# A change to a kernel

A Trainium2 kernel in Tile for eight cores. Each change is traced through the code before it is run; then its result is given, and at the end why.

## The inputs

From the reference program:

~~~python
kernel_name = 'mk_seq_postln_d1_jaxref_r8_73e5c8'
~~~

The reference program's inputs, by name, type and shape, before any split over the cores:

~~~text
L0_attn_x: bfloat16 [2, 1024, 256]
L0_attn_w_dkv: bfloat16 [256, 64]
L0_attn_w_kr: bfloat16 [256, 64]
L0_attn_w_uk: bfloat16 [64, 2048]
L0_attn_w_uv: bfloat16 [64, 2048]
L0_attn_w_dq: bfloat16 [256, 192]
L0_attn_w_qr: bfloat16 [192, 1024]
L0_attn_w_uq: bfloat16 [192, 2048]
L0_attn_w_o: bfloat16 [2048, 256]
L0_ffn_w1: bfloat16 [682, 256]
L0_ffn_w3: bfloat16 [682, 256]
L0_ffn_w2: bfloat16 [256, 682]
~~~

## The kernel

This version passes the check below.

~~~python
import numpy as np
import ml_dtypes
from contextlib import ExitStack
import concourse.bass as bass
import concourse.tile as tile
from concourse import mybir
BF = mybir.dt.bfloat16
HF = mybir.dt.float16
F32 = mybir.dt.float32
ACT = mybir.ActivationFunctionType
ALU = mybir.AluOpType
AX = mybir.AxisListType
S = 1024
D = 256
TOK = 256
HID = 682
HS = 86
SHIFT = 70.0
SCALE = float(1.0 / np.sqrt(np.float32(192.0)))
EPS = 1e-5
R_LO = float(np.exp(-80.0))
R_HI = float(np.exp(70.0))
BIAS = -SHIFT
ALL8 = ("core_a", "core_b", "hbm")
def input_shard_spec():
    return {
        "L0_attn_x": ("core_a", None, None),
        "L0_attn_w_uq": (None, ALL8),
        "L0_attn_w_uk": (None, ALL8),
        "L0_attn_w_uv": (None, ALL8),
        "L0_attn_w_o": (ALL8, None),
        "L0_ffn_w2": (ALL8, None),
    }
def _tables():
    inv = 1.0 / 10000.0 ** (np.arange(0, 64, 2, dtype=np.float32) / 64.0)
    ang = np.arange(S, dtype=np.float32)[:, None] * inv[None, :].astype(np.float32)
    cc = np.repeat(np.cos(ang).T, 2, axis=0)
    ss = np.repeat(np.sin(ang).T, 2, axis=0)
    ss[0::2] *= -1.0
    full = np.stack([np.concatenate([cc, cc]), np.concatenate([ss, ss])], axis=1)
    keys = np.concatenate([full[0:64, 0], full[0:64, 1]], axis=0)
    return np.ascontiguousarray(full).astype(np.float16), np.ascontiguousarray(keys).astype(np.float16)
def kernel(tc: tile.TileContext, ins: dict, outs: list) -> None:
    nc = tc.nc
    x = ins["L0_attn_x"]
    g = lambda n: ins["L0_attn_" + n]
    f = lambda n: ins["L0_ffn_" + n]
    out = outs[0]
    groups = [list(range(8))]
    full_np, keys_np = _tables()
    table = nc.inline_tensor(full_np, name="rope_tab")
    ktable = nc.inline_tensor(keys_np, name="rope_keys")
    eye_h = nc.inline_tensor(np.eye(128, dtype=np.float16), name="eye_h")
    eye_b = nc.inline_tensor(np.eye(128, dtype=ml_dtypes.bfloat16), name="eye_b")
    mk = np.ones((8, 128), np.float32)
    mk[7, 0:6] = 0.0
    mask_t = nc.inline_tensor(mk, name="mask_t")
    with ExitStack() as es:
        cp = es.enter_context(tc.sbuf_pool(name="const", bufs=1))
        wp = es.enter_context(tc.sbuf_pool(name="work", bufs=2))
        qp = es.enter_context(tc.sbuf_pool(name="qp", bufs=4))
        ppool = es.enter_context(tc.sbuf_pool(name="pt", bufs=5))
        psS = es.enter_context(tc.psum_pool(name="psS", bufs=2))
        psB = es.enter_context(tc.psum_pool(name="psB", bufs=1))
        xb = [cp.tile([128, 4, 256], BF, name=f"xb{i}") for i in range(2)]
        eyeb = cp.tile([128, 128], BF, name="eyeb")
        eyeh = cp.tile([128, 128], HF, name="eyeh")
        wuqs = cp.tile([96, 2, 256], BF, name="wuqs")
        wuks = cp.tile([64, 256], BF, name="wuks")
        wk = cp.tile([128, 2, 128], BF, name="wk")
        wdq = cp.tile([128, 2, 192], BF, name="wdq")
        kt = cp.tile([128, S], HF, name="kt")
        qt = cp.tile([128, 2, TOK], HF, name="qt")
        cols = ((0, 256), (256, 640), (640, 1024))
        wqr = [cp.tile([96, 2, hi - lo], BF, name=f"wqr{lo}") for lo, hi in cols]
        wqrs = [cp.tile([96, 2, hi - lo], BF, name=f"wqrs{lo}") for lo, hi in cols]
        wuvs = cp.tile([64, 256], BF, name="wuvs")
        wos = cp.tile([128, 2, 256], BF, name="wos")
        w13 = cp.tile([HS, 2, 256], BF, name="w13")
        w2s = cp.tile([32, 688], BF, name="w2s")
        xo = cp.tile([128, 2, 256], BF, name="xo")
        mask = cp.tile([128, 1], F32, name="mask")
        nc.sync.dma_start(out=xb[0][:], in_=x[0, 0:512].rearrange("(t p) d -> p t d", p=128))
        nc.scalar.dma_start(out=eyeb[:], in_=eye_b[:, :])
        nc.sync.dma_start(out=xb[1][:], in_=x[0, 512:1024].rearrange("(t p) d -> p t d", p=128))
        nc.scalar.dma_start(out=wuqs[:], in_=g("w_uq").rearrange("(r p) n -> p r n", p=96))
        nc.scalar.dma_start(out=wuks[:], in_=g("w_uk")[:, :])
        nc.sync.dma_start(out=wk[:, :, 0:64], in_=g("w_kr").rearrange("(c p) n -> p c n", p=128))
        nc.scalar.dma_start(out=wdq[:], in_=g("w_dq").rearrange("(c p) n -> p c n", p=128))
        nc.sync.dma_start(out=wk[:, :, 64:128], in_=g("w_dkv").rearrange("(c p) n -> p c n", p=128))
        nc.sync.dma_start(out=wqr[0][:], in_=g("w_qr")[:, 0:256].rearrange("(r p) n -> p r n", p=96))
        nc.sync.dma_start(out=kt[:, 0:512], in_=ktable[:, 0:512])
        nc.sync.dma_start(out=kt[:, 512:1024], in_=ktable[:, 512:1024])
        pid = nc.sync.partition_id()
        off = (pid % 4) * TOK
        nc.sync.dma_start(out=qt[:], in_=table[:, :, bass.ds(off, TOK)])
        hoff = nc.s_assert_within(pid * HS - (pid // 7) * 6, 0, HID - HS,
                                  skip_runtime_bounds_check_because="pid <= 7, and pid // 7 takes the last slice back to HID - HS")
        nc.sync.dma_start(out=wqr[1][:], in_=g("w_qr")[:, 256:640].rearrange("(r p) n -> p r n", p=96))
        nc.gpsimd.memset(w2s[:, 602:608], 0.0)
        for i, n in enumerate(("w1", "w3")):
            nc.sync.dma_start(out=w13[:, i, :], in_=f(n)[bass.ds(hoff, HS), :])
        nc.sync.dma_start(out=wqr[2][:], in_=g("w_qr")[:, 640:1024].rearrange("(r p) n -> p r n", p=96))
        nc.sync.dma_start(out=w2s[:, 0:602], in_=f("w2")[:, 0:602])
        nc.sync.dma_start(out=w2s[:, 608:688], in_=f("w2")[:, 602:682])
        nc.sync.dma_start(out=mask[:], in_=mask_t[bass.ds(pid, 1), :].rearrange("a p -> p a"))
        nc.sync.dma_start(out=wuvs[:], in_=g("w_uv")[:, :])
        nc.sync.dma_start(out=wos[:], in_=g("w_o").rearrange("(h p) n -> p h n", p=128))
        nc.sync.dma_start(out=eyeh[:], in_=eye_h[:, :])
        nc.sync.dma_start(out=xo[:], in_=x[0, bass.ds(off, TOK), :].rearrange("(t p) d -> p t d", p=128))
        mhalf = cp.tile([128, 1], F32, name="mhalf")
        nc.gpsimd.memset(mhalf[:], -0.5)
        ones = cp.tile([128, 128], F32, name="ones")
        nc.gpsimd.memset(ones[:], 1.0)
        z = cp.tile([128, 512], BF, name="z")
        nc.vector.memset(z[:], 0.0)
        warm = cp.tile([128, 1], F32, name="warm")
        nc.scalar.activation(warm[:], mhalf[:], ACT.Exp)
        es.enter_context(tc.manual_schedule(engines={mybir.EngineType.PE, mybir.EngineType.Activation, mybir.EngineType.DVE, mybir.EngineType.Pool}))
        def s_tile(dt=F32):
            return psS.tile([128, 2, 512], dt, name="ps_s")
        def bank(tag, shape, dt=F32):
            return psB.tile(shape, dt, name="ps_" + tag)
        def keep_warm(n, tag):
            zp = bank(tag, [128, 512])
            for _ in range(n):
                nc.tensor.matmul(zp[:], z[:, 0:128], z[:], start=True, stop=True)
        keep_warm(8, "C")
        pid_pe = nc.tensor.partition_id()
        off_pe = (pid_pe % 4) * TOK
        def swap(dst, src, eng):
            d = dst.rearrange("p (i two) -> p i two", two=2)
            v = src.rearrange("p (i two) -> p i two", two=2)
            for b in range(2):
                eng.tensor_copy(d[:, :, b], v[:, :, 1 - b])
        wks = cp.tile([128, 2, 128], BF, name="wks")
        for c in range(2):
            nc.gpsimd.tensor_copy(wks[:, c, 0:64], wk[:, c, 0:64])
            swap(wks[:, c, 64:128], wk[:, c, 0:64], nc.gpsimd)
        def swap_qr(i):
            for r in range(2):
                swap(wqrs[i][:, r], wqr[i][:, r], nc.gpsimd)
        swap_qr(0)
        wqk_all = cp.tile([96, 8, 256], HF, name="wqk_all")
        wvo_all = cp.tile([128, 8, 256], HF, name="wvo_all")
        wqk_own = cp.tile([96, 256], HF, name="wqk_own")
        tT = cp.tile([128, 512], BF, name="tT")
        xT = cp.tile([128, 2, S], BF, name="xT")
        def x_t(n):
            for c in range(2):
                p = s_tile(BF)[:, 0, :] if n == 0 else bank("AO"[c], [128, 512], BF)[:]
                for t in range(4):
                    nc.tensor.transpose(p[:, t * 128:(t + 1) * 128], xb[n][:, t, c * 128:(c + 1) * 128], eyeb[:])
                (nc.scalar.copy if c else nc.vector.tensor_copy)(xT[:, c, n * 512:(n + 1) * 512], p)
        x_t(0)
        p = bank("L", [128, 512], BF)
        for h in range(2):
            for r in range(2):
                nc.tensor.transpose(p[:, h * 192 + r * 96:h * 192 + r * 96 + 96], wuqs[:, r, h * 128:(h + 1) * 128], eyeb[0:96, 0:96])
        for h in range(2):
            nc.tensor.transpose(p[:, 384 + h * 64:448 + h * 64], wuks[:, h * 128:(h + 1) * 128], eyeb[0:64, 0:64])
        nc.vector.tensor_copy(tT[:], p[:])
        x_t(1)
        p = bank("L", [96, 2, 128])
        for h in range(2):
            for r in range(2):
                nc.tensor.matmul(p[:, r, h * 64:h * 64 + 64], tT[:, h * 192 + r * 96:h * 192 + r * 96 + 96],
                                 tT[:, 384 + h * 64:448 + h * 64], start=True, stop=True)
        nc.vector.tensor_copy(wqk_own[:], p[:].rearrange("p r n -> p (r n)"))
        with tc.collective(replica_groups=groups, shared_outs=[wqk_all[:]], sems=1) as cc:
            inc = cc.remote_dma_broadcast_einops(wqk_all[:], wqk_own[:], remote_sem=cc.sems[0], repeat="R p f -> S p R f")
            cc.wait_inc(cc.sems[0], inc, acquire=[wqk_all[:]])
        swap_qr(1)
        swap_qr(2)
        kn = cp.tile([128, S], HF, name="kn")
        pk = [s_tile()[:, 0, :] for _ in range(2)]
        for n in range(2):
            for c in range(2):
                nc.tensor.matmul(pk[n], wks[:, c, :], xT[:, c, n * 512:(n + 1) * 512], start=c == 0, stop=c == 1)
        ta = wp.tile([128, S], HF, name="kta")
        def rope_k(n):
            c = slice(n * 512, (n + 1) * 512)
            nc.vector.tensor_tensor(out=ta[:, c], in0=pk[n], in1=kt[:, c], op=ALU.mult)
            nc.vector.tensor_tensor(out=kn[0:64, c], in0=ta[0:64, c], in1=ta[64:128, c], op=ALU.add)
        rope_k(0)
        rope_k(1)
        cq = cp.tile([96, 2, TOK], HF, name="cq")
        pc = bank("A", [96, 2, 256])
        for m in range(2):
            for c in range(2):
                nc.tensor.matmul(pc[:, m, :], wdq[:, c, m * 96:m * 96 + 96], xT[:, c, bass.ds(off_pe, TOK)], start=c == 0, stop=c == 1)
        nc.scalar.copy(cq[:], pc[:])
        pl = [bank(t, [128, 512])[:] for t in "OC"]
        for n in range(2):
            for c in range(2):
                nc.tensor.matmul(pl[n], wk[:, c, :], xT[:, c, n * 512:(n + 1) * 512], start=c == 0, stop=c == 1)
            nc.scalar.copy(kn[64:128, n * 512:(n + 1) * 512], pl[n][64:128])
        v1 = cp.tile([128, 8, 65], HF, name="v1")
        nc.gpsimd.memset(v1[:, :, 64:65], 1.0)
        def values():
            pv = bank("C", [128, 8, 64])
            for t in range(8):
                for c in range(2):
                    nc.tensor.matmul(pv[:, t, :], xT[:, c, t * 128:(t + 1) * 128], wk[:, c, 64:128], start=c == 0, stop=c == 1)
            nc.scalar.copy(v1[:, :, 0:64], pv[:])
        qh = [cp.tile([128, 2, 2, 128], HF, name=f"qh{j}") for j in range(8)]
        def rope_q(j, tag="A"):
            part_j = 0 if j < 2 else 1 if j < 5 else 2
            lo = j * 128 - cols[part_j][0]
            ab = bank(tag, [128, 2, 256])
            for k, w in enumerate((wqr[part_j], wqrs[part_j])):
                for r in range(2):
                    nc.tensor.matmul(ab[:, k, :], w[:, r, lo:lo + 128], cq[:, r, :], start=r == 0, stop=r == 1)
            if j == 3:
                src = qp.tile([128, 2, 256], HF, name="qab")
                nc.scalar.copy(src[:], ab[:])
            else:
                src = ab
            tq = qp.tile([128, 2, 256], HF, name="qta")
            nc.vector.tensor_tensor(out=tq[:], in0=src[:], in1=qt[:], op=ALU.mult)
            for i in range(2):
                t = tq[i * 64:i * 64 + 64].rearrange("p k (b q) -> p k b q", b=2)
                (nc.vector if j < 2 else nc.gpsimd).tensor_tensor(out=qh[j][0:64, :, i, :], in0=t[:, 0], in1=t[:, 1], op=ALU.add)
        partners = {}
        def rope_mm(j, copy):
            part_j = 1 if j < 5 else 2
            lo = j * 128 - cols[part_j][0]
            a = bank("A", [128, 256])
            for r in range(2):
                nc.tensor.matmul(a[:], wqr[part_j][:, r, lo:lo + 128], cq[:, r, :], start=r == 0, stop=r == 1)
            ab = qp.tile([128, 2, 256], HF, name="qab")
            copy(ab[:, 0], a[:])
            for i in range(2):
                nc.sync.dma_start(out=ab[i::2, 1], in_=ab[1 - i::2, 0])
            partners[j] = ab
        def rope_fin(j):
            tq = qp.tile([128, 2, 256], HF, name="qta")
            nc.vector.tensor_tensor(out=tq[:], in0=partners[j][:], in1=qt[:], op=ALU.mult)
            for i in range(2):
                t = tq[i * 64:i * 64 + 64].rearrange("p k (b q) -> p k b q", b=2)
                (nc.vector if j in (4, 5, 6) else nc.gpsimd).tensor_tensor(out=qh[j][0:64, :, i, :], in0=t[:, 0], in1=t[:, 1], op=ALU.add)
        def lat_q(j, tag="L"):
            pq = bank(tag, [128, 2, 128])
            for r in range(2):
                nc.tensor.matmul(pq[:], wqk_all[:, j, r * 128:(r + 1) * 128], cq[:, r, :], start=r == 0, stop=r == 1)
            copy = nc.scalar.copy if j < 1 else nc.vector.tensor_copy
            for i in range(2):
                copy(qh[j][64:128, :, i, :], pq[i * 64:i * 64 + 64])
        olat = [cp.tile([128, 8, 2, 64], HF, name=f"olat{b}") for b in range(2)]
        rsum = cp.tile([128, 2, 8, 2], F32, name="rsum")
        pts, pos, accs, oTs = {}, {}, {}, {}
        def chunk(i):
            return i // 16, (i // 2) % 8, i % 2
        def scores(i):
            b, j, kh = chunk(i)
            ps = psS.tile([128, 4, 256], F32, name="ps_s")
            for kb in range(4):
                kk = (kh * 4 + kb) * 128
                nc.tensor.matmul(ps[:, kb, :], kn[:, kk:kk + 128], qh[j][:, b].rearrange("p i q -> p (i q)"), start=True, stop=True)
            pt = ppool.tile([128, 4, 2, 128], BF, name="ptile")
            nc.scalar.activation(pt[:].rearrange("p k i q -> p k (i q)"), ps[:], ACT.Exp, bias=BIAS, scale=SCALE)
            pts[i] = pt
        def pv(i):
            b, j, kh = chunk(i)
            if kh == 0:
                pos[0] = bank("A" if i == 30 else "O", [128, 2, 65])
            po = pos[0]
            pt = pts.pop(i)
            for u in range(2):
                for kb in range(4):
                    nc.tensor.matmul(po[:, u, :], pt[:, kb, u, :], v1[:, kh * 4 + kb, :], start=kh == 0 and kb == 0 and u == 0, stop=kh == 1 and kb == 3 and u == 1)
            if kh == 1:
                normalize(po, b, j)
        def normalize(po, b, j):
            l = rsum[:, b, j, :]
            nc.vector.reciprocal(l, po[:, :, 64])
            nc.vector.tensor_tensor(out=olat[b][:, j], in0=po[:, :, 0:64], in1=l.unsqueeze(2).to_broadcast([128, 2, 64]), op=ALU.mult)
        def o_t(b, js, tag):
            p = bank(tag, [128, len(js), 128], HF)
            for u, j in enumerate(js):
                nc.tensor.transpose(p[:, u, :], olat[b][:, j].rearrange("p h l -> p (h l)"), eyeh[:])
            oT = wp.tile([128, len(js), 128], HF, name=f"oT{len(js)}")
            nc.vector.tensor_copy(oT[:], p[:])
            for u, j in enumerate(js):
                oTs[b, j] = oT[:, u, :]
        def proj(b, js):
            if js[0] == 0:
                accs[b] = bank("C", [128, 256])
                nc.tensor.matmul(accs[b][:], eyeb[:], xo[:, b, :], start=True, stop=False)
            for j in js:
                nc.tensor.matmul(accs[b][:], oTs.pop((b, j)), wvo_all[:, j, :], start=False, stop=j == 7)
        sc = cp.tile([128, 8], F32, name="sc")
        neg = cp.tile([128, 3], F32, name="neg")
        part = cp.tile([128, 3], F32, name="part")
        part_all = cp.tile([128, 8, 3], F32, name="part_all")
        up_own = cp.tile([128, 344], BF, name="up_own")
        up_all = cp.tile([128, 8, 344], BF, name="up_all")
        dn_own = cp.tile([128, 192], BF, name="dn_own")
        dn_all = cp.tile([128, 8, 192], BF, name="dn_all")
        nc.gpsimd.memset(dn_own[:, 160:192], 0.0)
        w13T = cp.tile([128, 4, 768], BF, name="w13T")
        nc.gpsimd.memset(w13T[:, :, 688:768], 0.0)
        wuvT = cp.tile([128, 128], BF, name="wuvT")
        wvo_own = cp.tile([128, 256], HF, name="wvo_own")
        q13 = cp.tile([HS, 2, 256], BF, name="q13")
        q2 = cp.tile([32, 688], BF, name="q2")
        def gather(dst, src):
            with tc.collective(replica_groups=groups, shared_outs=[dst[:]], sems=1) as cc:
                inc = cc.remote_dma_broadcast_einops(dst[:], src[:], remote_sem=cc.sems[0], repeat="R p f -> S p R f")
                cc.wait_inc(cc.sems[0], inc, acquire=[dst[:]])
        nc.gpsimd.memset(part[:], 0.0)
        def abs_sum(i):
            src, n = ((w13[:, 0, :], HS), (w13[:, 1, :], HS), (w2s[:], 32))[i]
            with nc.allow_low_precision(reason="fp32 sums"):
                nc.vector.tensor_reduce(part[0:n, i:i + 1], src, axis=AX.X, op=ALU.add, apply_absolute_value=True)
            if i == 2:
                nc.gpsimd.tensor_scalar(out=part[:, 0:2], in0=part[:, 0:2], scalar1=mask[:, 0:1], scalar2=None, op0=ALU.mult)
                gather(part_all, part)
        def wvo_a():
            p = bank("C", [128, 128], BF)
            for h in range(2):
                nc.tensor.transpose(p[:, h * 64:h * 64 + 64], wuvs[:, h * 128:(h + 1) * 128], eyeb[0:64, 0:64])
            nc.vector.tensor_copy(wuvT[:], p[:])
        def wvo_b():
            p = bank("C", [128, 256])
            for h in range(2):
                nc.tensor.matmul(p[h * 64:h * 64 + 64, :], wuvT[:, h * 64:h * 64 + 64], wos[:, h, :], start=True, stop=True)
            nc.vector.tensor_copy(wvo_own[:], p[:])
            gather(wvo_all, wvo_own)
        tot = cp.tile([128, 3], F32, name="tot")
        def totals():
            nc.vector.tensor_reduce(tot[:], part_all[:].rearrange("p r k -> p k r"), axis=AX.X, op=ALU.add)
        def scales():
            p3 = bank("C", [128, 3])
            nc.tensor.matmul(p3[:], ones[:], tot[:], start=True, stop=True)
            nc.vector.tensor_scalar(out=sc[:, 0:3], in0=p3[:], scalar1=1.0 / (HID * D), scalar2=None, op0=ALU.mult)
            nc.vector.tensor_scalar(out=sc[:, 3:6], in0=sc[:, 0:3], scalar1=0.5, scalar2=None, op0=ALU.mult)
            nc.vector.tensor_scalar(out=neg[:], in0=sc[:, 0:3], scalar1=-0.5, scalar2=None, op0=ALU.mult)
            nc.vector.tensor_tensor(out=sc[:, 6:7], in0=sc[:, 0:1], in1=sc[:, 1:2], op=ALU.mult)
            nc.vector.tensor_tensor(out=sc[:, 6:7], in0=sc[:, 6:7], in1=sc[:, 5:6], op=ALU.mult)
        los = [cp.tile([128, n], BF, name=f"lo{i}") for i, n in enumerate((256, 256, 688))]
        his = [cp.tile([128, n], BF, name=f"hi{i}") for i, n in enumerate((256, 256, 688))]
        q_ops = ((w13[:, 0, :], q13[:, 0, :], HS), (w13[:, 1, :], q13[:, 1, :], HS), (w2s[:], q2[:], 32))
        def quant(i, step):
            src, dst, n = q_ops[i]
            lo, hi = los[i][0:n], his[i][0:n]
            if step == 0:
                nc.vector.tensor_scalar(out=lo, in0=src, scalar1=neg[0:n, i:i + 1], scalar2=None, op0=ALU.is_lt)
            elif step == 1:
                nc.vector.tensor_scalar(out=hi, in0=src, scalar1=sc[0:n, 3 + i:4 + i], scalar2=None, op0=ALU.is_gt)
            else:
                nc.vector.tensor_tensor(out=dst, in0=hi, in1=lo, op=ALU.subtract)
        def ffn_a():
            p = bank("L", [128, 4, HS], BF)
            for i in range(2):
                for c in range(2):
                    nc.tensor.transpose(p[:, c * 2 + i, :], q13[:, i, c * 128:(c + 1) * 128], eyeb[0:HS, 0:HS])
            nc.vector.tensor_copy(up_own[:], p[:].rearrange("p a b -> p (a b)"))
            gather(up_all, up_own)
            for a in range(4):
                nc.gpsimd.tensor_copy(w13T[:, a, 0:688].rearrange("p (r h) -> p r h", r=8), up_all[:, :, a * HS:(a + 1) * HS])
        def ffn_b():
            p = bank("L", [128, 6, 32], BF)
            for k in range(6):
                m = min(128, 688 - k * 128)
                nc.tensor.transpose(p[0:m, k, :], q2[:, k * 128:k * 128 + m], eyeb[0:32, 0:32])
            nc.vector.tensor_copy(dn_own[:, 0:160], p[:, 0:5, :].rearrange("p a b -> p (a b)"))
            nc.vector.tensor_copy(dn_own[0:48, 160:192], p[0:48, 5, :])
            gather(dn_all, dn_own)
        epsb = cp.tile([128, 1], F32, name="epsb")
        nc.gpsimd.memset(epsb[:], EPS)
        def act_table(func):
            junk = wp.tile([128, 1], F32, name="junk")
            nc.scalar.activation(junk[:], ones[:, 0:1], func)
        def ln_stats(src, on_act=False):
            st = wp.tile([128, 6], F32, name="st")
            mv = wp.tile([128, 2], F32, name="mv")
            nc.vector.bn_stats(st[:], src)
            nc.vector.bn_aggr(mv[:], st[:])
            rs = wp.tile([128, 1], F32, name="rs")
            if on_act:
                sd = wp.tile([128, 1], F32, name="sd")
                nc.scalar.activation(sd[:], mv[:, 1:2], ACT.Sqrt, bias=epsb[:])
                nc.vector.reciprocal(rs[:], sd[:])
                return mv, rs
            ve = wp.tile([128, 1], F32, name="ve")
            nc.vector.tensor_scalar(out=ve[:], in0=mv[:, 1:2], scalar1=EPS, scalar2=None, op0=ALU.add)
            nc.gpsimd.tensor_tensor(out=rs[:], in0=ve[:], in1=mhalf[:, 0:1], op=ALU.pow)
            return mv, rs
        def ln_apply(dst, src, mv, rs):
            nc.vector.tensor_scalar(out=dst, in0=src, scalar1=mv[:, 0:1], scalar2=rs[:], op0=ALU.subtract, op1=ALU.mult)
        every = [cp.tile([128, 8, 256], BF, name=f"every{b}") for b in range(2)]
        y = [cp.tile([128, 256], BF, name=f"y{b}") for b in range(2)]
        flag = cp.tile([128, 1], F32, name="flag")
        flag_all = cp.tile([128, 8, 1], F32, name="flag_all")
        st8 = {}
        def t_stats(b, on_act=False):
            st8[b, "ln"] = ln_stats(accs[b][:], on_act)
        def t_apply(b):
            x1h = wp.tile([128, 256], HF, name="x1h")
            ln_apply(x1h[:], accs[b][:], *st8[b, "ln"])
            st8[b, "x1h"] = x1h
        def t_tr(b):
            x1T = wp.tile([128, 2, 128], HF, name="x1T")
            p = bank("L", [128, 2, 128], HF)
            for c in range(2):
                nc.tensor.transpose(p[:, c, :], st8[b, "x1h"][:, c * 128:(c + 1) * 128], eyeh[:])
            nc.vector.tensor_copy(x1T[:], p[:])
            st8[b, "x1T"] = x1T
            st8[b, "gT"] = wp.tile([128, 6, 128], BF, name="gT")
        def t_up(b, n, wide, tag="A"):
            x1T = st8[b, "x1T"]
            p = s_tile()[:, :, 0:256] if wide else bank(tag, [128, 2, 256])[:]
            for kk in range(2):
                k = n * 2 + kk
                for i in range(2):
                    for c in range(2):
                        nc.tensor.matmul(p[:, i, kk * 128:(kk + 1) * 128], w13T[:, c * 2 + i, k * 128:(k + 1) * 128], x1T[:, c, :], start=c == 0, stop=c == 1)
            th = qp.tile([128, 256], F32, name="th")
            st8[b, n] = p, th
            nc.scalar.activation(th[:], p[:, 0, :], ACT.Tanh, scale=sc[:, 3:4])
        def t_gate(b, n):
            (p, th), gT = st8[b, n], st8[b, "gT"]
            nc.vector.scalar_tensor_tensor(out=th[:], in0=th[:], scalar=1.0, in1=p[:, 0, :], op0=ALU.add, op1=ALU.mult)
            nc.vector.scalar_tensor_tensor(out=gT[:, 2 * n:2 * n + 2, :].rearrange("p k t -> p (k t)"), in0=th[:], scalar=sc[:, 6:7], in1=p[:, 1, :], op0=ALU.mult, op1=ALU.mult)
        def t_down(b, on_act=False, order=range(6)):
            gT = st8[b, "gT"]
            p = bank("L", [128, 256])
            nc.tensor.matmul(p[:], eyeh[:], st8[b, "x1h"][:], start=True, stop=False)
            for k in order:
                nc.tensor.matmul(p[:], gT[:, k, :], dn_all[:, :, k * 32:(k + 1) * 32], start=False, stop=k == order[-1])
            st8[b, "p2"], st8[b, "ln2"] = p, ln_stats(p[:], on_act)
        def t_out(b):
            ln_apply(y[b][:], st8[b, "p2"][:], *st8[b, "ln2"])
        def flags():
            ok = wp.tile([128, 16, 2], F32, name="ok")
            l = rsum[:].rearrange("p b j i -> p (b j i)")
            o = ok[:].rearrange("p a b -> p (a b)")
            nc.vector.tensor_scalar(out=o, in0=l, scalar1=R_LO, scalar2=None, op0=ALU.is_ge)
            nc.vector.scalar_tensor_tensor(out=o, in0=l, scalar=R_HI, in1=o, op0=ALU.is_le, op1=ALU.mult)
            with nc.allow_low_precision(reason="0 or 1"):
                nc.vector.tensor_reduce(flag[:], o, axis=AX.X, op=ALU.min)
        def send(b, parts=1):
            rows = out[:, :, :].flatten_outer_dims().rearrange("(r b p) n -> b p r n", r=8, b=2)[b]
            n = 128 // parts
            cuts = [slice(i * n, (i + 1) * n) for i in range(parts)]
            with tc.collective(replica_groups=groups, shared_outs=[every[b][:]], sems=parts) as cc:
                incs = [cc.remote_dma_broadcast_einops(every[b][c], y[b][c], remote_sem=m, repeat="R p f -> S p R f") for c, m in zip(cuts, cc.sems)]
                for c, m, inc in zip(cuts, cc.sems, incs):
                    cc.wait_inc(m, inc, acquire=[every[b][c]])
            for c in cuts:
                nc.sync.dma_start(out=rows[c], in_=every[b][c])
        rope_q(0)
        lat_q(0)
        rope_q(1, "O")
        values()
        scores(0)
        lat_q(1)
        abs_sum(0)
        scores(1)
        rope_q(2)
        abs_sum(1)
        fill = {
            0: [(lat_q, 2), (rope_q, 3)], 1: [(lat_q, 3), (rope_mm, 4, nc.scalar.copy)], 2: [(rope_mm, 5, nc.vector.tensor_copy), (abs_sum, 2), (wvo_a,)],
            3: [(lat_q, 4), (rope_fin, 4)], 4: [(rope_mm, 6, nc.scalar.copy), (wvo_b,)], 5: [(lat_q, 5), (rope_fin, 5)],
            6: [(rope_mm, 7, nc.vector.tensor_copy), (totals,)], 7: [(lat_q, 6), (rope_fin, 6)], 8: [(scales,)], 9: [(rope_fin, 7), (lat_q, 7), (quant, 0, 0)],
            10: [(o_t, 0, (0, 1), "A"), (quant, 0, 1), (quant, 0, 2)], 11: [(proj, 0, (0, 1)), (quant, 1, 0), (quant, 1, 1)],
            12: [(o_t, 0, (2, 3), "A"), (quant, 1, 2)], 13: [(proj, 0, (2, 3)), (ffn_a,), (quant, 2, 0)], 14: [(o_t, 0, (4, 5), "A"), (quant, 2, 1)],
            15: [(proj, 0, (4, 5)), (quant, 2, 2)], 16: [(ffn_b,)],
            17: [(o_t, 0, (6, 7), "A")], 18: [(proj, 0, (6, 7)), (t_stats, 0)], 19: [(t_apply, 0)], 20: [(o_t, 1, (0, 1), "A")],
            22: [(t_tr, 0), (proj, 1, (0, 1))], 23: [(t_up, 0, 0, False, "A")],
            24: [(t_up, 0, 1, False, "L"), (t_gate, 0, 0)], 25: [(t_up, 0, 2, False, "A"), (t_gate, 0, 1)], 26: [(o_t, 1, (2, 3), "L"), (t_gate, 0, 2)],
            27: [(t_down, 0), (proj, 1, (2, 3))], 28: [(o_t, 1, (4, 5), "A")], 29: [(proj, 1, (4, 5)), (t_out, 0), (send, 0)],
        }
        for i in range(32):
            if i + 2 < 32:
                scores(i + 2)
            late = i != 31 and (i % 2 or i == 30)
            if late:
                pv(i)
            for fn, *a in fill.get(i, ()):
                fn(*a)
            if not late:
                pv(i)
        act_table(ACT.Sqrt)
        o_t(1, (6, 7), "L")
        proj(1, (6, 7))
        keep_warm(7, "O")
        t_stats(1, True)
        act_table(ACT.Tanh)
        t_apply(1)
        t_tr(1)
        flags()
        gather(flag_all, flag)
        x1T, gT = st8[1, "x1T"], st8[1, "gT"]
        hs, ths, h3s = [], [], {}
        for n in range(3):
            hs.append([s_tile()[:, 0, 0:256] if n < 2 else bank("A", [128, 256])[:], bank("OCL"[n], [128, 256])[:]])
        for n, i in ((0, 0), (1, 0), (0, 1), (2, 0), (2, 1), (1, 1)):
            h = hs[n][i]
            for kk in range(2):
                k = n * 2 + kk
                for c in range(2):
                    nc.tensor.matmul(h[:, kk * 128:(kk + 1) * 128], w13T[:, c * 2 + i, k * 128:(k + 1) * 128], x1T[:, c, :], start=c == 0, stop=c == 1)
        for n in range(3):
            h = hs[n]
            th = qp.tile([128, 256], BF, name="thb")
            nc.scalar.activation(th[:], h[0], ACT.Tanh, scale=sc[:, 3:4])
            ths.append(th)
        def gate_a(n):
            nc.vector.scalar_tensor_tensor(out=ths[n][:], in0=ths[n][:], scalar=1.0, in1=hs[n][0], op0=ALU.add, op1=ALU.mult)
        def gate_b(n):
            o = gT[:, 2 * n:2 * n + 2, :].rearrange("p k t -> p (k t)")
            if n in h3s:
                nc.vector.tensor_tensor(out=o, in0=ths[n][:], in1=h3s[n][:], op=ALU.mult)
            else:
                nc.vector.scalar_tensor_tensor(out=o, in0=ths[n][:], scalar=sc[:, 6:7], in1=hs[n][1], op0=ALU.mult, op1=ALU.mult)
        gate_a(0)
        gate_a(1)
        for n in (2, 1):
            h3s[n] = qp.tile([128, 256], BF, name="h3s")
            nc.scalar.activation(h3s[n][:], hs[n][1], ACT.Copy, scale=sc[:, 6:7])
        act_table(ACT.Sqrt)
        gate_b(0)
        gate_a(2)
        gate_b(2)
        gate_b(1)
        good = wp.tile([128, 1], F32, name="good")
        nc.vector.tensor_reduce(good[:], flag_all[:, :, 0], axis=AX.X, op=ALU.min)
        t_down(1, True, (0, 1, 4, 5, 2, 3))
        pg = bank("C", [1, 1])
        nc.tensor.matmul(pg[:], good[:], ones[:, 0:1], start=True, stop=True)
        t_out(1)
        ngood = cp.tile([1, 1], mybir.dt.int32, name="ngood")
        nc.vector.tensor_copy(ngood[:], pg[:])
        send(1, 2)
        count = nc.values_load(ngood[0:1, 0:1], min_val=0, max_val=128)
        with tc.If(count < 128):
            for b in range(2):
                for j in range(8):
                    po = bank("O", [128, 2, 65])
                    for i in range(2):
                        ps = s_tile()
                        for n in range(2):
                            nc.tensor.matmul(ps[:, n, :], qh[j][:, b, i, :], kn[:, n * 512:(n + 1) * 512], start=True, stop=True)
                        mx = wp.tile([128, 1], F32, name="mx")
                        nc.vector.tensor_reduce(mx[:], ps[:].rearrange("p n k -> p (n k)"), axis=AX.X, op=ALU.max)
                        nm = wp.tile([128, 1], F32, name="nm")
                        nc.vector.tensor_scalar(out=nm[:], in0=mx[:], scalar1=-SCALE, scalar2=None, op0=ALU.mult)
                        pe = wp.tile([128, 8, 128], BF, name="pe")
                        nc.scalar.activation(pe[:].rearrange("p k q -> p (k q)"), ps[:].rearrange("p n k -> p (n k)"), ACT.Exp, bias=nm[:], scale=SCALE)
                        pp = bank("A", [128, 8, 128], BF)
                        for kb in range(8):
                            nc.tensor.transpose(pp[:, kb, :], pe[:, kb, :], eyeb[:])
                        pt = wp.tile([128, 8, 128], BF, name="pt2")
                        nc.vector.tensor_copy(pt[:], pp[:])
                        for kb in range(8):
                            nc.tensor.matmul(po[:, i, :], pt[:, kb, :], v1[:, kb, :], start=kb == 0, stop=kb == 7)
                    normalize(po, b, j)
                for m in range(4):
                    o_t(b, (2 * m, 2 * m + 1), "L")
                    proj(b, (2 * m, 2 * m + 1))
                t_stats(b)
                t_apply(b)
                t_tr(b)
                for n in range(3):
                    t_up(b, n, False)
                    t_gate(b, n)
                t_down(b)
                t_out(b)
                send(b)
~~~

## The check

Each version is built for the chip and then run in the instruction-level simulator with its race detector on. The run must end, and the outputs must be finite and agree with the reference within bounds. A version can fail by a data race, a semaphore race, a deadlock, NaN or inf, wrong values, a read of memory that it has not written, or a refusal by the build. The simulator fills memory that was never written with NaN and refuses most reads of bytes that still belong to an earlier tile. Tile gives a tile its slot at its first write; tiles of one tag take their slots in the order in which the code first writes them, while other ready work may be reordered; a deadlock over slots is found when the kernel is built.

## Change 1, to the kernel above

~~~diff
--- before.py
+++ after.py
@@ -285,7 +285,7 @@
                 oTs[b, j] = oT[:, u, :]
         def proj(b, js):
             if js[0] == 0:
-                accs[b] = bank("C", [128, 256])
+                accs[b] = bank("CL"[b], [128, 256])
                 nc.tensor.matmul(accs[b][:], eyeb[:], xo[:, b, :], start=True, stop=False)
             for j in js:
                 nc.tensor.matmul(accs[b][:], oTs.pop((b, j)), wvo_all[:, j, :], start=False, stop=j == 7)
@@ -408,28 +408,33 @@
             nc.vector.tensor_copy(x1T[:], p[:])
             st8[b, "x1T"] = x1T
             st8[b, "gT"] = wp.tile([128, 6, 128], BF, name="gT")
-        def t_up(b, n, wide, tag="A"):
+        def t_up(b, n, i, tag):
             x1T = st8[b, "x1T"]
-            p = s_tile()[:, :, 0:256] if wide else bank(tag, [128, 2, 256])[:]
+            if i == 0:
+                st8[b, n] = bank(tag, [128, 2, 256]), qp.tile([128, 256], F32, name="th")
+            p, th = st8[b, n]
             for kk in range(2):
                 k = n * 2 + kk
-                for i in range(2):
-                    for c in range(2):
-                        nc.tensor.matmul(p[:, i, kk * 128:(kk + 1) * 128], w13T[:, c * 2 + i, k * 128:(k + 1) * 128], x1T[:, c, :], start=c == 0, stop=c == 1)
-            th = qp.tile([128, 256], F32, name="th")
-            st8[b, n] = p, th
-            nc.scalar.activation(th[:], p[:, 0, :], ACT.Tanh, scale=sc[:, 3:4])
+                for c in range(2):
+                    nc.tensor.matmul(p[:, i, kk * 128:(kk + 1) * 128], w13T[:, c * 2 + i, k * 128:(k + 1) * 128], x1T[:, c, :], start=c == 0, stop=c == 1)
+            if i == 1:
+                nc.scalar.activation(th[:], p[:, 0, :], ACT.Tanh, scale=sc[:, 3:4])
         def t_gate(b, n):
             (p, th), gT = st8[b, n], st8[b, "gT"]
             nc.vector.scalar_tensor_tensor(out=th[:], in0=th[:], scalar=1.0, in1=p[:, 0, :], op0=ALU.add, op1=ALU.mult)
             nc.vector.scalar_tensor_tensor(out=gT[:, 2 * n:2 * n + 2, :].rearrange("p k t -> p (k t)"), in0=th[:], scalar=sc[:, 6:7], in1=p[:, 1, :], op0=ALU.mult, op1=ALU.mult)
-        def t_down(b, on_act=False, order=range(6)):
+        def t_down(b, ks, tag, on_act=False):
             gT = st8[b, "gT"]
-            p = bank("L", [128, 256])
-            nc.tensor.matmul(p[:], eyeh[:], st8[b, "x1h"][:], start=True, stop=False)
-            for k in order:
-                nc.tensor.matmul(p[:], gT[:, k, :], dn_all[:, :, k * 32:(k + 1) * 32], start=False, stop=k == order[-1])
-            st8[b, "p2"], st8[b, "ln2"] = p, ln_stats(p[:], on_act)
+            if (b, "down") not in st8:
+                st8[b, "down"] = [bank(tag, [128, 256]), 6]
+                nc.tensor.matmul(st8[b, "down"][0][:], eyeh[:], st8[b, "x1h"][:], start=True, stop=False)
+            p = st8[b, "down"][0]
+            for k in ks:
+                st8[b, "down"][1] -= 1
+                nc.tensor.matmul(p[:], gT[:, k, :], dn_all[:, :, k * 32:(k + 1) * 32], start=False, stop=st8[b, "down"][1] == 0)
+            if st8[b, "down"][1] == 0:
+                del st8[b, "down"]
+                st8[b, "p2"], st8[b, "ln2"] = p, ln_stats(p[:], on_act)
         def t_out(b):
             ln_apply(y[b][:], st8[b, "p2"][:], *st8[b, "ln2"])
         def flags():
@@ -468,9 +473,9 @@
             12: [(o_t, 0, (2, 3), "A"), (quant, 1, 2)], 13: [(proj, 0, (2, 3)), (ffn_a,), (quant, 2, 0)], 14: [(o_t, 0, (4, 5), "A"), (quant, 2, 1)],
             15: [(proj, 0, (4, 5)), (quant, 2, 2)], 16: [(ffn_b,)],
             17: [(o_t, 0, (6, 7), "A")], 18: [(proj, 0, (6, 7)), (t_stats, 0)], 19: [(t_apply, 0)], 20: [(o_t, 1, (0, 1), "A")],
-            22: [(t_tr, 0), (proj, 1, (0, 1))], 23: [(t_up, 0, 0, False, "A")],
-            24: [(t_up, 0, 1, False, "L"), (t_gate, 0, 0)], 25: [(t_up, 0, 2, False, "A"), (t_gate, 0, 1)], 26: [(o_t, 1, (2, 3), "L"), (t_gate, 0, 2)],
-            27: [(t_down, 0), (proj, 1, (2, 3))], 28: [(o_t, 1, (4, 5), "A")], 29: [(proj, 1, (4, 5)), (t_out, 0), (send, 0)],
+            21: [(t_tr, 0)], 22: [(t_up, 0, 0, 0, "A")], 23: [(t_up, 0, 0, 1, "A")], 24: [(t_up, 0, 1, 0, "L"), (t_gate, 0, 0)], 25: [(t_up, 0, 1, 1, "L")],
+            26: [(t_up, 0, 2, 0, "A"), (t_gate, 0, 1)], 27: [(t_up, 0, 2, 1, "A"), (proj, 1, (0, 1))], 28: [(t_down, 0, (0, 1, 2, 3), "C"), (t_gate, 0, 2)],
+            29: [(t_down, 0, (4, 5), "C"), (o_t, 1, (2, 3, 4, 5), "A")], 31: [(proj, 1, (2, 3, 4, 5)), (t_out, 0), (send, 0)],
         }
         for i in range(32):
             if i + 2 < 32:
@@ -483,7 +488,7 @@
             if not late:
                 pv(i)
         act_table(ACT.Sqrt)
-        o_t(1, (6, 7), "L")
+        o_t(1, (6, 7), "A")
         proj(1, (6, 7))
         keep_warm(7, "O")
         t_stats(1, True)
@@ -527,7 +532,7 @@
         gate_b(1)
         good = wp.tile([128, 1], F32, name="good")
         nc.vector.tensor_reduce(good[:], flag_all[:, :, 0], axis=AX.X, op=ALU.min)
-        t_down(1, True, (0, 1, 4, 5, 2, 3))
+        t_down(1, (0, 1, 4, 5, 2, 3), "L", True)
         pg = bank("C", [1, 1])
         nc.tensor.matmul(pg[:], good[:], ones[:, 0:1], start=True, stop=True)
         t_out(1)
@@ -558,14 +563,15 @@
                             nc.tensor.matmul(po[:, i, :], pt[:, kb, :], v1[:, kb, :], start=kb == 0, stop=kb == 7)
                     normalize(po, b, j)
                 for m in range(4):
-                    o_t(b, (2 * m, 2 * m + 1), "L")
+                    o_t(b, (2 * m, 2 * m + 1), "A")
                     proj(b, (2 * m, 2 * m + 1))
                 t_stats(b)
                 t_apply(b)
                 t_tr(b)
                 for n in range(3):
-                    t_up(b, n, False)
+                    t_up(b, n, 0, "A")
+                    t_up(b, n, 1, "A")
                     t_gate(b, n)
-                t_down(b)
+                t_down(b, range(6), "A")
                 t_out(b)
                 send(b)
~~~

### Trace

1. Hunks in the diff's order:
- `proj`: `accs[b]` goes to tag `ps_C` for b=0 and `ps_L` for b=1.
- `t_up`: split into halves i=0 (allocates `p` and `th`) and i=1 (ends with the Tanh); `wide` is dropped.
- `t_down`: takes `ks` and `tag`, keeps `[tile, 6]` under `st8[b, "down"]`, and may be called in pieces.
- `fill`: entries 21 to 31 are rearranged; `o_t` with four heads makes the new tag `oT4`; `send` for b=0 moves from 29 to 31.
- Tail: `o_t(1, (6, 7), "A")`, and `t_down(1, ..., "L", True)`.
- `tc.If`: `o_t` on A, `t_up` twice on A, `t_down` on A.

2. PSUM space. `psS` holds two tiles of [128,2,512] fp32, which is 4 KiB each, so four banks. `psB` has tags A, O, C, L with one slot each, four banks, total eight. No new PSUM tag appears. The new transpose tile [128,4,128] in fp16 is 1024 bytes, inside one 2 KiB bank. SBUF growth is `oT4`, 1024 bytes times two.

3. Tag L from trip 16. `ffn_b` writes L and its two `tensor_copy` into `dn_own` read it. At 21, `t_tr(0)` writes L, and the copy to `x1T` reads it. At 24 and 25, `t_up(0, 1, ...)` writes L; Tanh at 25 and `t_gate(0, 1)` at 26 read it. At 27 `proj(1, (0, 1))` first-writes `accs[1]` in L. Does anything else claim L while `accs[1]` is live? From 27 to the tail, `t_down(0)` uses "C", `o_t(1, (2, 3, 4, 5))` uses "A", `o_t(1, (6, 7))` uses "A". The next L tile is the one in `t_tr(1)`, after `t_apply(1)`, the last reader of `accs[1]`. The old `o_t(1, (6, 7), "L")` would have blocked here, and that is the line the diff moved.

4. Tag C. `accs[0]` is first written at 11, closed by `stop=j == 7` at 18, read by `t_stats` at 18 and `t_apply` at 19. Nothing takes C from 20 to 27. At 28 `t_down(0, (0,1,2,3), "C")` first-writes C. Its readers are `ln_stats` at 29 and `t_out(0)` at 31. The following C tile is `hs[1][1]`, written in the tail after both. Then `pg` takes C after `h3s[1]` has read `hs[1][1]`; that Activation comes earlier in the code, so the chain holds.

5. Tag A. At 20, `o_t(1, (0, 1), "A")` and its copy. At 22 and 23, `t_up(0, 0, ...)`; `t_gate(0, 0)` at 24. At 26 and 27, `t_up(0, 2, ...)`; `t_gate(0, 2)` at 28. At 29, `o_t(1, (2,3,4,5), "A")` and its copy. At 30, `pv(30)` opens `pos[0]` on "A"; trip 31 ends it with `normalize`. Does trip 31's fill touch A before `pv(31)`? It holds `proj` (L), `t_out` (reads C) and `send`, so no. After the loop `o_t(1, (6, 7), "A")` needs A freed by `normalize(po, 1, 7)`, which also makes the `olat` it reads. Then `hs[2][0]`. Each new first write has its predecessor's last reader earlier in the code.

6. In-order queues and a possible cycle: the manual schedule fixes order on PE, Activation, DVE and Pool.
- Trip 26: PE's `t_up(0, 2, 0, "A")` waits for `t_gate(0, 0)` on DVE from trip 24, which waits for the Tanh of trip 23.
- Trip 27: `proj(1, (0, 1))` waits for `t_gate(0, 1)` of 26, needing Tanh of 25.
- Trip 28: `t_down` on k=0..3 needs gates 0 and 1, both earlier.
- Trip 29: k=4,5 and the transposes wait for `t_gate(0, 2)` of 28, needing Tanh of 27.
- Trip 30: `pv(30)` waits for the `oT4` copy of 29; in front of it on DVE stand `normalize` of 29 and `ln_stats`, whose PE matmuls precede.
Every edge points to an earlier trip or an earlier line of the same trip, so the queues drain.

7. Are the operands ready? `chunk(i)` gives b=1 at i=16+2j+kh. Heads 2 to 5 finish at i=21, 23, 25, 27; the transpose at 29 follows `normalize` of 27. Heads 0 and 1 finish at 19; their transpose is at 20. `oTs[1, 0]` and `oTs[1, 1]` live in an `oT2` slot from 20 to 27. Two `oT2` slots exist and no other `oT2` tile is written until after the loop.

8. Accumulation in `t_up`. The order is i=0: kk=0 c=0,1; kk=1 c=0,1; then i=1 likewise. The Trainium skill's page on PSUM says `first_mm` clears bits, not data, over the whole bank. Can a later `start=c == 0` harm a half-open sum? Each c pair is adjacent, and matmuls issued between trips 22 and 23 go to other banks. Data of the finished i=0 half remains. Tanh runs only under `if i == 1`, after the last write, so ScalarE does not read the bank between the halves.

9. Accumulation in `t_down`. First call: identity with `start=True`, then the counter goes 6→2 and no stop is set. Second call: 1, then 0 at k=5, giving `stop=True`, `ln_stats` and `del`. For b=1, the order (0,1,4,5,2,3) reaches zero at k=3. Between trips 28 and 29 no other matmul targets C: scores use psS, `pv(28)` and `pv(29)` use O. The `accs[1]` group in L stays open from 27 to the tail and likewise has L alone. In trip 28 `t_gate(0, 2)` writes `gT[:, 4:6]`, after reads of 0 to 3, disjoint columns; the k=4,5 reads come at 29.

10. Pool rotation for statistics. `mv` and `rs` have two slots: `t_stats(0)` at 18 (used at 19), `t_down(0)` at 29 (used at 31), `t_stats(1)` in the tail, then `t_down(1)`. The third reuses the first, whose reader is done at 19; the fourth reuses the second, read by `t_out(0)` at 31 before. `x1h` of b=0 is read at 28; b=1 takes the other slot.

11. Collectives. `send(0)` remains after `gather(dn_all)` and before `gather(flag_all)`, so the order on all cores is one sequence. `every[0]` is written nowhere else before. The Pool `pow` of `ln_stats` at 29 precedes the send at 31, so the send's need for `y[0]` has no backward edge.

12. `tc.If` body. b=0: `pp` on A, copied; `o_t` on A, copied; `accs[0]` on C; `t_tr` on L; three `t_up` on A, each followed by its gate; `t_down` on A, read by `t_out`. Then b=1 starts `pp` on A after that. `accs[1]` on L is open while `o_t` uses A, and `t_tr(1)` follows `t_apply(1)`. The `"down"` key was deleted after each earlier use, so a fresh bank is taken. Signatures match at every call: `t_down(b, range(6), "A")`, `t_up(b, n, 0, "A")`.

13. Weighing. Numerically the same products are summed, with unchanged operands and dtypes. The riskiest new access is `accs[1]` held in the one-slot tag L from trip 27; the moved `o_t(1, (6, 7), "A")`, with `t_down` on "C", keeps L free of rivals until `t_apply(1)`. No fault was met, and the version is expected to pass.

Verdict before the run: it passes the check (chance of passing: 93 in 100).

### Result

The version passed the check.

## Why change 1 passed

A near version deadlocked:

~~~text
concourse.bass_interp.DeadlockException: Deadlock detected!
Tile ps_L_2375 (needed by I-2376, InstMatmult from kernel.py::281) is waiting for a slot of tag 'ps_L' (without tag= or offset=, a tile's tag is its name) of pool 'psB' (bufs=1); all of that tag's slots are held by ps_L_2371.
If the tiles on a line above must be live at the same time, raise bufs= for their tag or give some of them another tag.
Core 0, ins I-2377, InstMatmult from kernel.py::281 deadlocked waiting for instruction I-2376, InstMatmult from kernel.py::281 to start in instruction I-2377
[cut]
~~~

From that version to this one:

~~~diff
--- before.py
+++ after.py
@@ -564,5 +564,5 @@
                     normalize(po, b, j)
                 for m in range(4):
-                    o_t(b, (2 * m, 2 * m + 1), "L")
+                    o_t(b, (2 * m, 2 * m + 1), "A")
                     proj(b, (2 * m, 2 * m + 1))
                 t_stats(b)
~~~

`accs[b] = bank("CL"[b], [128, 256])` puts `accs[1]` in tag `ps_L`, which has one slot because `psB` has `bufs=1`. The tile is live from the first `proj` of a half until `t_apply(1)` reads it, so every tile first written in between must use another tag.

The place easiest to miss is the `tc.If` body, which interleaves `o_t` and `proj` four times. The line that keeps it right is `o_t(b, (2 * m, 2 * m + 1), "A")`.

The near version had "L" there. For b=1, m=0 the transposes take L and are copied out; `proj` then opens `accs[1]` in L. At m=1 the next `o_t` needs L, while the reads that would free it, in `t_stats` and `t_apply`, come after all four `m`. The message says `ps_L_2375` waits for a slot held by `ps_L_2371`. It does not name the code variables, but it places the waiting matmuls at line 281, which by the hunk headers is the `nc.tensor.transpose` line of `o_t`, so 2375 is that transpose tile. The holder 2371 is `accs[1]`: the three numbers between them fit the three matmuls of `proj` at m=0, the identity and two heads. For b=0 the sum is in C, so nothing clashes.

In the main path, `o_t(1, (6, 7), "A")` and the fill entries from 27 on also leave L alone until `t_tr(1)`. The one-slot limit is in the code; the wait is in the message.

The trace in hindsight. The forecast was right. Steps 3 and 12 decided it: step 3 lists the claims on L while `accs[1]` is live, and step 12 says "`accs[1]` on L is open while `o_t` uses A", which is exactly the line the near version lacked. Step 12 is brief, and it does not run m=0 and m=1 for b=1, where the clash would appear.



The result settles the slot order of steps 3 to 6 and 12 for the build, and the numbers of steps 8 and 9 for the simulator. Behaviour on a chip is not run.

To carry over. When a long-lived accumulator moves to another one-slot PSUM tag, list every tile of that tag first written between its first matmul and its last reader, on the rarely taken `tc.If` path as well as in the main loop.
